# A change to a kernel

A Trainium2 kernel in raw Bass. Each change is traced through the code before it is run; then its result is given, and at the end why.

## The inputs

From the reference program:

~~~python
kernel_name = 'mk_decoder_postln_d2_seqx_r4_19e76b'
~~~

The reference program's inputs, by name, type and shape:

~~~text
x: float32 [4, 512, 512]
fside_BxS2xS2_0: float32 [4, 512, 512]
ctx_1024: float32 [4, 512, 256]
L0_attn_in_proj_w: float32 [2048, 512]
L0_attn_conv_w: float32 [1024, 4]
L0_attn_conv_b: float32 [1024]
L0_attn_x_proj_w: float32 [160, 1024]
L0_attn_dt_proj_w: float32 [1024, 128]
L0_attn_dt_proj_b: float32 [1024]
L0_attn_A_log: float32 [1024, 16]
L0_attn_D: float32 [1024]
L0_attn_out_proj_w: float32 [512, 1024]
L0_ffn_w_gate: float32 [2048, 512]
L0_ffn_w_up: float32 [2048, 512]
L0_ffn_w_down: float32 [512, 2048]
L1_attn_mu_x: float32 [512]
L1_attn_Wx1: float32 [512, 160]
L1_attn_Wx2: float32 [5, 32, 512]
L1_attn_Wr: float32 [512, 256]
L1_attn_Ww1: float32 [512, 64]
L1_attn_Ww2: float32 [64, 256]
L1_attn_bw: float32 [256]
L1_attn_Wk: float32 [512, 256]
L1_attn_Wv: float32 [512, 512]
L1_attn_Wg: float32 [512, 512]
L1_attn_bonus: float32 [32, 8]
L1_attn_gn_w: float32 [16]
L1_attn_gn_b: float32 [16]
L1_attn_Wo: float32 [512, 512]
L1_xattn_in_proj_w: float32 [512, 256]
L1_xattn_conv_w: float32 [512, 1, 4]
L1_xattn_conv_b: float32 [512]
L1_xattn_x_proj_w: float32 [48, 512]
L1_xattn_dt_proj_w: float32 [512, 16]
L1_xattn_dt_proj_b: float32 [512]
L1_xattn_A_log: float32 [512, 16]
L1_xattn_D: float32 [512]
L1_ffn_Wr: float32 [512, 8]
L1_ffn_Wg: float32 [8, 512, 352]
L1_ffn_Wu: float32 [8, 512, 352]
L1_ffn_Wd: float32 [8, 352, 512]
L1_ffn_Sg: float32 [512, 1408]
L1_ffn_Su: float32 [512, 1408]
L1_ffn_Sd: float32 [1408, 512]
L1_ffn_Wsg: float32 [512, 1]
~~~

## The kernel

This version passes the check below. Parts that the changes do not touch are left out, as marked.

~~~python
from contextlib import ExitStack, contextmanager
from itertools import zip_longest
import concourse.bass as bass
from concourse import mybir
F32 = mybir.dt.float32
BF16 = mybir.dt.bfloat16
ALU = mybir.AluOpType
ACT = mybir.ActivationFunctionType
AX = mybir.AxisListType
P = 128
T = 512
KM = 4
B = 4
NST = 16
GRP = 4
# ... lines 16 to 23 left out
J1, KI1, TR1 = 4, 2, 16
FFN_TILES = 16
NEXP, FEXP = 8, 352
# ... lines 27 to 41 stand in the diff
W_MIX = W_FFN + hidden_slots(FFN_TILES)
W_WO = W_MIX + 8
W_PREP0 = W_WO + 2
W_MOE = W_PREP0 + 5
NSLOTS = W_MOE + hidden_slots(MOE_TILES)
PARAMS = {}
# ... lines 48 to 55 left out
def expert_pieces(tile):
    cuts, pieces = {0, P}, []
# ... lines 58 to 68 left out
class WeightStream:
    def __init__(self, source, ring, landed, used, first, skip=None):
        self.source, self.ring, self.landed, self.used = source, ring, landed, used
        self.first = first
# ... lines 73 to 98 left out
    def tell(self, product):
        if self.owed:
            product.then_inc(self.used, self.owed)
            self.owed = 0
class WeightSplitter:
# ... lines 104 to 122 left out
    def rest_part(self, pe, n, ident, minus):
        before = sum(self.by_pe(i) for i in range(n))
# ... lines 125 to 127 left out
        for c in range(3):
            at = slice(c * T, (c + 1) * T)
# ... lines 130 to 132 left out
    def take_rest(self, act, n):
        act.wait_ge(self.rest, sum(self.by_pe(i) for i in range(n + 1)))
        act.activation(self.parts[n % SPLIT_RING][:, 1, :], self.banks.rearrange("p c t -> p (c t)"), ACT.Copy).then_inc(self.low_act, 1)
# ... lines 136 to 147 left out
    def high_part(self, act, n):
# ... lines 149 to 151 left out
        act.activation(self.parts[n % SPLIT_RING][:, 0, :], self.whole[n % SPLIT_RING], ACT.Copy).then_inc(self.high_done, 1)
# ... lines 153 to 158 left out
def high(x):
    flat = x.bitcast(BF16)
    if len(x.shape) == 3:
        return flat.rearrange("p k (t two) -> p k t two", two=2)[:, :, :, 1]
    return flat.rearrange("p (t two) -> p t two", two=2)[:, :, 1]
# ... lines 164 to 167 left out
def product(k, pe, out, w, at, m, x_hi, x_lo, start, stop, rows=P, tell=False):
    rows = rows if isinstance(rows, slice) else slice(0, rows)
    w_hi, w_lo = w[rows, 0, at:at + m], w[rows, 1, at:at + m]
    mm = pe.matmul(out, w_hi, x_hi, start=start, stop=False)
    if tell:
        k.w.tell(mm)
    pe.matmul(out, w_hi, x_lo, start=False, stop=False)
    return pe.matmul(out, w_lo, x_hi, start=False, stop=stop)
def stream_block(k, sp, slots_end, last=NSLOTS):
    k.w.load_until(sp, slots_end, RING - 1, last)
def prepare_scan(nc, k, which, slot, last, residual=None, residual_src=None, weights=None, weights_src=None):
    J, KI, TR = ((J0, KI0, TR0), (J1, KI1, TR1))[which]
    xin = (k.xn, k.ctxT)[which]
    xlo = k.xn_lo[:, 0:KI, :]
    ylo = k.y_lo[:, 0:J, :]
    y, dt, dtx = (k.y0, k.dt0, k.dtx0) if which == 0 else (k.y1, k.dt1, k.dtx1)
    NM = J0 if which == 1 else 0
    tiles_per_slot = 3 if which == 0 else J
    low_slot, dt_slot = (slot + 3, slot + 4) if which == 0 else (slot + 2, slot + 2)
    gate_slots = (slot + 1, slot + 4, slot + 6)
    mixer_slots = (slot + 3, slot + 5, slot + 7)
    first_bank = 4 * which
    cw, cb, dtb = ((k.cw0, k.cb0, k.dtb0), (k.cw1, k.cb1, k.dtb1))[which]
    with ExitStack() as ctx:
        def sem(name):
            return k.sem(f"prep{which}_{name}")
        padded, proj, copied, tap, conv, th, xs = [sem(n) for n in ("padded", "proj", "copied", "tap", "conv", "th", "xs")]
        ts_mm, bcs_mm, ts_in, bcs_in = [sem(n) for n in ("ts_mm", "bcs_mm", "ts_in", "bcs_in")]
        dtp, absd, zread = [sem(n) for n in ("dtp", "absd", "zread")]
# ... lines 197 to 203 stand in the diff
        tt = [scratch[:, 2572 + i * T:2572 + (i + 1) * T] for i in range(2)]
        ts = scratch[0:TR, 7168:7168 + T]
        ts_lo = halves(k.hh[0][0:TR, 0:T // 2])
        bcs = k.scan_rows
        ym_lo = halves(k.dt0[:, 0:4, :].rearrange("p j t -> p (j t)")).rearrange("p (j t) -> p j t", t=T)
        rlo = halves(k.held[:, 0:2, :].rearrange("p j t -> p (j t)")).rearrange("p (j t) -> p j t", t=T)
        gt = [k.held[:, 2 + i, :] for i in range(2)]
        half = J // 2
        dt_banks = (0, 1, 2, 3) if which == 0 else (4, 5)
        def dt_bank(j):
# ... lines 214 to 219 stand in the diff
            k.w.load_until(sp, slot + 1, RING - 1, last)
            if which == 1:
                sp.dma_start(residual, residual_src).then_inc(res_in, 16)
                sp.dma_start(weights, weights_src).then_inc(weights_in, 16)
            stream_block(k, sp, slot + (5 if which == 0 else 8), last)
            if which == 1:
                sp.wait_ge(weights_in, 16)
        @blk.tensor
        def _(pe):
            wts = [None]
            def project(j):
                if j % tiles_per_slot == 0:
                    wts[0] = k.w.wait(pe, slot + j // tiles_per_slot)
                at = (j % tiles_per_slot) * KI * P
# ... lines 234 to 239 left out
                if j % tiles_per_slot == tiles_per_slot - 1 or j == J - 1:
                    k.w.done()
            def gate(j):
                wt = k.w.wait(pe, gate_slots[j // 3])
# ... lines 244 to 247 left out
                for c in range(KM):
                    if j == 0:
                        pe.wait_ge(gsplit, c + 1)
                    mm = product(k, pe, gate_bank(j), wt, ((j % 3) * KM + c) * P, P, high(residual[:, c, :]), rlo[:, c, :],
                                 c == 0, c == KM - 1, tell=(c == 0))
                mm.then_inc(gproj, 1)
            def mix(j):
                wt = k.w.wait(pe, mixer_slots[j // 3])
                pe.wait_ge(msplit, j + 1)
                for m in range(KM):
                    product(k, pe, k.ps[:, m, :], wt, ((j % 3) * KM + m) * P, P, high(k.y0[:, j, :]), ym_lo[:, j, :],
                            j == 0, j == J0 - 1, tell=True)
            for j in range(J):
                if j >= 4:
                    pe.wait_ge(copied, j - 3)
                project(j)
            if NM:
# ... lines 265 to 267 left out
            wt = k.w.wait(pe, low_slot)
            width = TR + 2 * NST
            for c in range(J):
                pe.wait_ge(ysplit, c + 1)
                mm = product(k, pe, k.ps[0:TR, 4, :], wt, c * width, TR, high(y[:, c, :]), ylo[:, c, :], c == 0, c == J - 1,
                             tell=(c == 0))
            mm.then_inc(ts_mm, 1)
            for c in range(J):
                mm = product(k, pe, k.ps[0:2 * NST, 5, :], wt, c * width + TR, 2 * NST, high(y[:, c, :]), ylo[:, c, :],
                             c == 0, c == J - 1)
# ... lines 278 to 280 left out
            if NM:
                mix(0)
            wt = k.w.wait(pe, dt_slot)
            at = 0 if low_slot != dt_slot else J * width
            pe.wait_ge(tsplit, 1)
            for j in range(J):
                if which == 1 and j == 1:
                    pe.wait_ge(bcs_in, 1)
                if j >= len(dt_banks):
                    pe.wait_ge(zread, j + 1 - len(dt_banks))
# ... lines 291 to 298 stand in the diff
                k.w.done()
                gate(5)
                k.w.done()
                mix(3)
                gate(6)
                mix(4)
                gate(7)
                mix(5)
                k.w.done(2)
                mix(6)
                mix(7)
                k.w.done()
        @blk.scalar
        def _(act):
            def copy_x(j):
                act.wait_ge(proj, j + 1)
                if j >= 2:
                    act.wait_ge(conv, 3 * (j - 1))
                act.activation(hp[j % 2][:, 3:515], k.ps[:, first_bank + j % 4, :], ACT.Copy).then_inc(copied, 1)
            def first_tap(j):
# ... lines 319 to 321 left out
                act.activation(v[j % 3], hp[j % 2][:, 0:T], ACT.Identity, bias=cb[:, j:j + 1],
                               scale=cw[:, 4 * j:4 * j + 1]).then_inc(tap, 1)
# ... lines 324 to 328 left out
            def gate_tanh(j):
                act.wait_ge(gproj, j + 1)
                if j >= 2:
                    act.wait_ge(mgate, j - 1)
                act.activation(gt[j % 2], gate_bank(j), ACT.Tanh, scale=0.5).then_inc(gth, 1)
            act.wait_ge(padded, 1)
            for j in range(J):
                copy_x(j)
                if j >= 2:
                    silu_tanh(j - 2)
                first_tap(j)
            silu_tanh(J - 2)
            if NM:
                gate_tanh(0)
            silu_tanh(J - 1)
            if NM:
# ... lines 345 to 347 left out
            act.activation(ts, k.ps[0:TR, 4, :], ACT.Copy).then_inc(ts_in, 1)
            act.wait_ge(bcs_mm, 1)
            act.activation(bcs, k.ps[0:2 * NST, 5, :], ACT.Copy).then_inc(bcs_in, 1)
            for j in range(J):
                act.wait_ge(dtp, j + 1)
                act.activation(dt[:, j, :], dt_bank(j), ACT.Abs, bias=dtb[:, j:j + 1]).then_inc(absd, 1)
            for i in range(2):
                act.wait_ge(absd, (i + 1) * half)
                act.activation(dt[:, i * half:(i + 1) * half, :], dt[:, i * half:(i + 1) * half, :], ACT.Exp, scale=-1.0).then_inc(spexp, 1)
            for j in range(3, NM):
                gate_tanh(j)
# ... lines 359 to 364 stand in the diff
                pool.wait_ge(mgate, j + 1)
                low(pool, ym_lo[:, j, :], k.y0[:, j, :]).then_inc(msplit, 1)
            pool.tensor_copy(k.spread.rearrange("p (n c) -> p n c", c=32),
                             k.ident[0:32, 0:32, None].broadcast_to([32, 2 * NST, 32])).then_inc(spread, 1)
            for j in range(J):
                pool.wait_ge(xs, j + 1)
                low(pool, ylo[:, j, :], y[:, j, :]).then_inc(ysplit, 1)
            for j in range(NM):
                mixer_low(j)
        @blk.vector
        def _(dve):
            def finish_x(j):
                dve.wait_ge(th, j + 1)
                dve.scalar_tensor_tensor(out=y[:, j, :], in0=tt[j % 2], scalar=1.0, in1=v[j % 3],
                                         op0=ALU.add, op1=ALU.mult).then_inc(xs, 1)
            def gate(j):
                dve.wait_ge(gth, j + 1)
                dve.scalar_tensor_tensor(out=gt[j % 2], in0=gt[j % 2], scalar=1.0, in1=gate_bank(j),
                                         op0=ALU.add, op1=ALU.mult).then_inc(gdone, 1)
# ... lines 384 to 390 left out
            for j in range(J):
                dve.wait_ge(tap, j + 1)
                for c in range(1, 4):
                    if c > 1:
                        dve.wait_ge(conv, 3 * j + c - 1)
                    dve.scalar_tensor_tensor(out=v[j % 3], in0=hp[j % 2][:, c:c + T], scalar=cw[:, 4 * j + c:4 * j + c + 1],
                                             in1=v[j % 3], op0=ALU.mult, op1=ALU.add).then_inc(conv, 1)
                if j >= 1:
                    finish_x(j - 1)
                if NM and j == 1:
                    dve.wait_ge(res_in, 16)
                    for c in range(KM):
                        low(dve, rlo[:, c, :], residual[:, c, :]).then_inc(gsplit, 1)
            finish_x(J - 1)
            for j in range(min(NM, 3)):
# ... lines 406 to 408 left out
            for j in range(J):
                dve.wait_ge(absd, j + 1)
# ... lines 411 to 416 stand in the diff
                dve.wait_ge(zread, (i + 1) * half)
                dve.tensor_tensor(dt[:, part, :], dt[:, part, :], dtx[:, part, :], ALU.add).then_inc(dtsum, 1)
                if which == 1:
                    dve.wait_ge(dtsum, i + 1)
                    dve.tensor_tensor(dtx[:, part, :], dt[:, part, :], y[:, part, :], ALU.mult)
def hidden_and_scan(nc, k, tag, tiles, slot, which, gated, last, splitter=None):
    J = None if which is None else (J0, J1)[which]
    if which is not None:
        y, dt, dtx, rate, skip = (k.y0, k.dt0, k.dtx0, k.a0, k.d0) if which == 0 else (k.y1, k.dt1, k.dtx1, k.a1, k.d1)
# ... lines 426 to 431 stand in the diff
            return k.sem(f"{tag}_{name}")
        if splitter:
            splitter.begin([sem(n) for n in splitter.SEMAPHORES])
        def split_now(step, lag=0):
            if not splitter or step >= blocks:
                return []
            count = len(splitter.slots)
            first, end = [at * (count + 2) // blocks for at in (step, step + 1)]
# ... lines 440 to 446 stand in the diff
        t2 = k.moe_t if gated else k.ffn_t
# ... lines 448 to 462 stand in the diff
            return states(s).rearrange("p (n t) -> p n t", n=GRP)
        def weight_pieces(jt):
            return expert_pieces(jt) if jt < ROUTED else [(0, P, NEXP)]
        @blk.sync
        def _(sp):
            stream_block(k, sp, slot + (hidden_slots(tiles) if tiles else 0), last)
            if splitter:
# ... lines 470 to 480 stand in the diff
                at = slice(32 * (s % 4), 32 * (s % 4) + 32)
                pe.matmul(dt_bank, k.headmean[at, :], dt[at, s // 4, :], start=True, stop=True).then_inc(dt_mm, 1)
            def spread_dtx(s):
                if s >= 1:
                    pe.wait_ge(inp, s)
                at = slice(32 * (s % 4), 32 * (s % 4) + 32)
                if which == 0:
                    pe.wait_ge(dtx_in, s // 4 + 1)
                    source = k.dtx_now[at, s // 4 % 2, :]
                else:
                    source = dtx[at, s // 4, :]
                pe.matmul(dtx_bank, k.headmean[at, :], source, start=True, stop=True).then_inc(dtx_mm, 1)
            def reduce_quad(j):
# ... lines 494 to 501 stand in the diff
                                       start=(n == 0), stop=(n == GRP - 1), skip_group_check=True)
                mm.then_inc(reduced, 1)
            def gate(jt):
                wt = k.w.wait(pe, slot + jt)
                if jt >= 2:
                    pe.wait_ge(silu, jt - 1)
                for c in range(KM):
                    mm = product(k, pe, gate_bank(jt), wt, c * P, P, high(k.xr[:, c, :]), xlo[:, c, :], c == 0, c == KM - 1,
                                 tell=(c == 0))
                mm.then_inc(gate_mm, 1)
            def up(jt):
                wt = k.w.wait(pe, slot + jt)
                if jt >= 2:
                    pe.wait_ge(hid, jt - 1)
                for c in range(KM):
                    mm = product(k, pe, up_bank(jt), wt, (KM + c) * P, P, high(k.xr[:, c, :]), xlo[:, c, :], c == 0, c == KM - 1)
                mm.then_inc(up_mm, 1)
# ... lines 519 to 550 stand in the diff
                spread_dt(1)
            for step in range(steps):
                if step + 1 < blocks:
                    spread_dtx(step + 1)
                if step + 2 < blocks:
                    spread_dt(step + 2)
                if step + 1 < tiles:
# ... lines 558 to 562 left out
                if step % 4 == 0 and 4 <= step <= blocks:
                    reduce_quad(step // 4 - 1)
                if LAG <= step + 1 < pieces + LAG:
                    down_piece(step + 1 - LAG)
                if step + 1 < tiles:
# ... lines 568 to 576 stand in the diff
                    act.wait_ge(scanned, s - 1)
                for n in range(GRP):
                    a = act.activation(k.da[s % 2][:, n, 1:T], dt_bank[:, 1:T], ACT.Exp, scale=rate[:, GRP * s + n:GRP * s + n + 1])
                a.then_inc(decay, 1)
            def gate_tanh(jt):
                act.wait_ge(gate_mm, jt + 1)
                if jt >= 2:
# ... lines 584 to 594 stand in the diff
                if step + 1 < blocks:
                    decays(step + 1)
                if step + 1 < tiles:
# ... lines 598 to 601 left out
                    if n is not None:
                        splitter.high_part(act, n)
        @blk.vector
# ... lines 605 to 612 stand in the diff
            def inputs_of(j):
                dve.tensor_tensor(k.dtx_now[:, j % 2, :], dt[:, j, :], y[:, j, :], ALU.mult).then_inc(dtx_in, 1)
            def scan(s):
                dve.wait_ge(decay, s + 1)
                dve.wait_ge(inp, s + 1)
                dve.tensor_tensor_scan(states(s), k.da[s % 2][:, :, :].rearrange("p n t -> p (n t)"), states(s), 0.0,
                                       ALU.mult, ALU.add).then_inc(scanned, 1)
            def finish_y(j):
                dve.wait_ge(reduced, j + 1)
                dve.scalar_tensor_tensor(out=y[:, j, :], in0=y[:, j, :], scalar=skip[:, j:j + 1], in1=y_bank,
                                         op0=ALU.mult, op1=ALU.add).then_inc(yout, 1)
            def silu_gate(jt):
                dve.wait_ge(th, jt + 1)
                dve.scalar_tensor_tensor(out=t2[jt % 2], in0=t2[jt % 2], scalar=1.0, in1=gate_bank(jt),
                                         op0=ALU.add, op1=ALU.mult).then_inc(silu, 1)
            def times_up(jt):
# ... lines 629 to 635 stand in the diff
                h = held[:, jt % HELD, :]
                dve.wait_ge(hid, jt + 1)
                for a, b, e in weight_pieces(jt):
                    op = dve.tensor_tensor(h[a:b, :], h[a:b, :], k.gates[a:b, e, :], ALU.mult)
                op.then_inc(weighted, 1)
            def low_part(jt):
                dve.wait_ge(weighted if gated else hid, jt + 1)
                low(dve, held_lo[jt % HELD], held[:, jt % HELD, :]).then_inc(hidlo, 1)
            def take_down(p):
# ... lines 645 to 660 stand in the diff
                    scan(step)
                    for n in split_now(step, 1):
                        if not splitter.by_pe(n):
                            splitter.low_part(dve, n)
                if step + 1 < blocks:
                    inputs(step + 1)
                if LAG <= step < pieces + LAG:
                    take_down(step - LAG)
                if step % 4 == 1 and 5 <= step <= blocks + 1:
                    finish_y(step // 4 - 1)
                if step < tiles:
                    silu_gate(step)
                    times_up(step)
                if gated and step < tiles:
                    times_weight(step)
                if step < tiles:
# ... lines 677 to 680 left out
        def _(pool):
            for s in range(blocks):
                pool.wait_ge(scanned, s + 1)
                pool.tensor_tensor(quartet(s), quartet(s), k.out_rows, ALU.mult).then_inc(read, 1)
def layer_norm(nc, k, tag, parts, slots_end, last, store=None, load=None, ranges=()):
    with ExitStack() as ctx:
        def sem(name):
            return k.sem(f"{tag}_{name}")
# ... lines 689 to 722 left out
        def _(act):
            for h in range(2):
                for pair in range(2):
                    act.wait_ge(cent, 2 * h + pair + 1)
                    act.activation(half(k.xr, h, pair), half(k.xc, h, pair), ACT.Square).then_inc(sq, 1)
# ... lines 728 to 732 left out
            for h in range(2):
                act.wait_ge(ln, h + 1)
                act.activation(factor[h], factor[h], ACT.Exp, scale=-0.5).then_inc(rs, 1)
        @blk.vector
        def _(dve):
            for h in range(2):
                for pair in range(2):
                    dve.tensor_tensor(half(k.xc, h, pair), half(parts, h, pair), half(k.xr, h, pair), ALU.add).then_inc(res, 1)
            for h in range(2):
                dve.wait_ge(mean, h + 1)
                for pair in range(2):
                    dve.tensor_tensor(half(k.xc, h, pair), half(k.xc, h, pair), over(mean_bank[h]), ALU.subtract).then_inc(cent, 1)
            for dst, src in ranges:
                dve.tensor_reduce(dst, src, AX.X, ALU.max, apply_absolute_value=True).then_inc(ranged, 1)
            for h in range(2):
                dve.wait_ge(rs, h + 1)
                for pair in range(2):
                    dve.tensor_tensor(half(k.xr, h, pair), half(k.xc, h, pair), over(factor[h]), ALU.mult).then_inc(out, 1)
def quant_linear(nc, k, tag, kt, xt, wt, w_range, hidden, slots_end, last):
    with ExitStack() as ctx:
        def sem(name):
            return k.sem(f"{tag}_{name}")
# ... lines 755 to 776 left out
        def _(dve):
# ... lines 778 to 802 left out
            for s in range(2):
# ... lines 804 to 807 left out
                dve.tensor_scalar(q1[:, rows, :], q1[:, rows, :], -QMAX, ROUND, ALU.max, ALU.add).then_inc(q, 1)
# ... lines 809 to 816 left out
            if hidden:
                dve.wait_ge(hth, 1)
                dve.scalar_tensor_tensor(out=A[:, 0:2, :], in0=A[:, 0:2, :], scalar=1.0, in1=H[:, 0:2, :],
                                         op0=ALU.add, op1=ALU.mult).then_inc(hact, 1)
# ... lines 821 to 824 left out
        def _(act):
# ... lines 826 to 829 left out
            for c in range(kt):
                act.activation(ws[:, c, :], wt[:, c, :], ACT.Copy, scale=col(4)[:, c:c + 1]).then_inc(smooth_w, 1)
            for s in range(2):
                for c in range(kt):
                    act.wait_ge(back, s * kt + c + 1)
                    act.activation(qT[:, s, c, :], psb[:, 4 * s + c, 0:T], ACT.Copy).then_inc(copied, 1)
            act.wait_ge(scale_bc, 1)
            act.activation(k.row[:], k.ps[:, 4, :], ACT.Copy).then_inc(bc_copied, 1)
            if hidden:
                act.wait_ge(out, 2)
                act.activation(A[:, 0:2, :], H[:, 0:2, :], ACT.Tanh, scale=0.5).then_inc(hth, 1)
# ... lines 841 to 866 left out
def mix_inputs(nc, k, slot, last):
    with ExitStack() as ctx:
# ... lines 869 to 874 left out
        def _(dve):
            dve.tensor_scalar(k.delta[:, :, 0:1], k.xr[:, :, 0:1], -1.0, None, ALU.mult).then_inc(dl, 1)
            for c in range(KM + 1):
                if c < KM:
                    dve.tensor_tensor(k.delta[:, c, 1:T], k.xr[:, c, 0:T - 1], k.xr[:, c, 1:T], ALU.subtract).then_inc(dl, 1)
                if c >= 1:
                    dve.wait_ge(dl, c + 1)
                    dve.scalar_tensor_tensor(out=k.mx[0][:, c - 1, :], in0=k.delta[:, c - 1, :], scalar=k.mu[:, c - 1:c],
                                             in1=k.xr[:, c - 1, :], op0=ALU.mult, op1=ALU.add).then_inc(mixed, 1)
# ... lines 884 to 892 left out
        def _(pe):
            wt = k.w.wait(pe, slot)
# ... lines 895 to 907 left out
def mix_projections(nc, k, slot, last):
    with ExitStack() as ctx:
        mus, mult, added, msplit, outp, taken, lowr, lsplit, gth, gdone = [
            k.sem(f"mixp_{n}") for n in ("mus", "mult", "added", "msplit", "outp", "taken", "lowr", "lsplit", "gth", "gdone")]
# ... lines 912 to 917 left out
        def _(pe):
            def free_bank(n):
                if n >= 4:
                    pe.wait_ge(taken, n - 3)
                return k.ps[:, 4 + n % 4, :]
            slots = (slot, slot + 1, slot + 2, slot + 3, slot + 5)
            def mixes(i):
                wt = k.w.wait(pe, slots[i])
# ... lines 926 to 932 left out
            for i in range(5):
                if i + 1 < 5 and i != 3:
                    mixes(i + 1)
                wt = k.w.wait(pe, slots[i])
# ... lines 937 to 950 left out
                for o in range(2 if i in (0, 2) else 4):
                    if o == 2:
                        wt = k.w.wait(pe, slots[i] + 1)
                        if i == 3:
                            mixes(4)
                    at = 512 + (o % 2) * KM * P if o < 2 else (o - 2) * KM * P
# ... lines 957 to 963 left out
        def _(dve):
            def gates():
                for o in range(4):
                    dve.wait_ge(gth, o + 1)
                    dve.scalar_tensor_tensor(out=k.gg[:, o, :], in0=k.gg[:, o, :], scalar=1.0, in1=k.ps[:, 4 + (11 + o) % 4, :],
                                             op0=ALU.add, op1=ALU.mult).then_inc(gdone, 1)
# ... lines 970 to 983 left out
        def _(pool):
            for i in range(5):
                for f in range(KM):
                    pool.wait_ge(mult, i * KM + f + 1)
                    pool.tensor_tensor(k.mx[i % 2][:, f, :], k.mx[i % 2][:, f, :], k.xr[:, f, :], ALU.add).then_inc(added, 1)
        @blk.scalar
        def _(act):
            dst = [k.rr[:, 0, :], k.rr[:, 1, :], None, k.ew[:, 0, :], k.ew[:, 1, :], k.kk[:, 0, :], k.kk[:, 1, :]]
            dst += [k.vv[:, o, :] for o in range(4)]
            for n in range(15):
                act.wait_ge(outp, n + 1)
                bank = k.ps[:, 4 + n % 4, :]
                if n == 2:
                    act.activation(k.lowrank[:], bank[0:64, :], ACT.Tanh).then_inc(lowr, 1)
                    act.wait_ge(lowr, 1)
                    act.activation(k.junk[:, 0:1], k.eps[:, 0:1], ACT.Copy).then_inc(taken, 1)
                elif n in (3, 4):
                    act.activation(dst[n], bank, ACT.Exp, bias=k.bw[:, n - 3:n - 2]).then_inc(taken, 1)
                elif n < 11:
                    act.activation(dst[n], bank, ACT.Copy).then_inc(taken, 1)
                else:
                    act.activation(k.gg[:, n - 11, :], bank, ACT.Tanh, scale=0.5).then_inc(gth, 1)
def mix_scan(nc, k, slots_end, last):
# ... lines 1007 to 1013 stand in the diff
        NB = len(kvb)
        def read_states(engine, g, a, b):
            quartet = lambda region: region.rearrange("p (v t) -> p v t", v=4)[:, a:b, :]
            return engine.tensor_tensor(quartet(kvb[g % NB]), quartet(k.hh[g % 2][:, 0:2048]),
                                        k.rr[:, g // 4, None, :].broadcast_to([P, b - a, T]), ALU.mult)
# ... lines 1019 to 1022 left out
        def _(act):
            for q in range(2):
                for i in range(4):
                    a = act.activation(k.da[q][:, i, 1:T], k.ew[:, q, 1:T], ACT.Exp, scale=-1.0)
                a.then_inc(decay, 1)
            for c in range(KM):
                act.activation(k.offset[:, c, :], k.gg[:, c, :], ACT.Copy, scale=k.gnb[:, c:c + 1])
                act.activation(k.gg[:, c, :], k.gg[:, c, :], ACT.Copy, scale=k.gnw[:, c:c + 1]).then_inc(scaled, 1)
        @blk.gpsimd
        def _(pool):
            pool.memset(k.hh[0][:, 0:1], 0.0)
            pool.memset(k.hh[1][:, 0:1], 0.0).then_inc(zero, 1)
            pool.wait_ge(zero, 1)
# ... lines 1036 to 1042 stand in the diff
                low(dve, k.vv_lo[:, m, :], k.vv[:, m, :]).then_inc(vsplit, 1)
            for q in range(2):
                dve.scalar_tensor_tensor(out=k.rbk[:, q, :], in0=k.rr[:, q, :], scalar=k.bonus[:, q:q + 1], in1=k.kk[:, q, :],
# ... lines 1046 to 1049 left out
            for g in range(G):
# ... lines 1051 to 1055 left out
                                  k.kk[:, q, None, :].broadcast_to([P, 4, T]), ALU.mult).then_inc(kv, 1)
                dve.wait_ge(kv, g + 1)
# ... lines 1058 to 1067 stand in the diff
            for c in range(KM):
                dve.wait_ge(bv, c + 1)
                dve.wait_ge(red, KM + c + 1)
                dve.tensor_tensor(k.oo[:, c, :], k.oo[:, c, :], k.ps[:, c, :], ALU.add).then_inc(osum, 1)
        @blk.tensor
        def _(pe):
            def spread(g):
# ... lines 1075 to 1078 left out
                for i in range(4):
                    sel = k.key_rows_b[32 * i:32 * i + 32, q, :]
                    row = slice(32 * i, 32 * i + 32)
                    mm = pe.matmul(k.ps[:, 4 + i, :], sel, high(k.vv[row, m, :]), start=True, stop=False)
# ... lines 1083 to 1086 left out
            spread(0)
            spread(1)
            for g in range(G):
                q, m = divmod(g, 4)
                if g + 2 < G:
                    spread(g + 2)
                if g == G - 1:
                    pe.wait_ge(rb, 2)
                    pe.wait_ge(kv, G)
                    for half in range(2):
                        mm = pe.matmul(k.ps[:, 4, :], k.key_sum[half], k.rbk[:, half, :], start=(half == 0), stop=(half == 1))
# ... lines 1098 to 1105 stand in the diff
def mix_output(nc, k, slot, last):
    with ExitStack() as ctx:
        mean, cent, sq, var, ln, rs, gat, nrm, out, gsplit = [
# ... lines 1109 to 1116 left out
        def _(pe):
# ... lines 1118 to 1124 left out
            for c in range(KM):
                if c % 2 == 0:
                    wt = k.w.wait(pe, slot + c // 2)
# ... lines 1128 to 1134 left out
        def _(dve):
# ... lines 1136 to 1142 left out
            for c in range(KM + 1):
# ... lines 1144 to 1146 left out
                if c >= 1:
                    dve.wait_ge(nrm, c)
                    dve.tensor_tensor(o[:, c - 1, :], o[:, c - 1, :], k.offset[:, c - 1, :], ALU.add).then_inc(out, 1)
# ... lines 1150 to 1155 left out
        def _(act):
            for c in range(KM):
                act.wait_ge(cent, c + 1)
                act.activation(k.xc[:, c, :], o[:, c, :], ACT.Square).then_inc(sq, 1)
# ... lines 1160 to 1164 left out
            act.activation(k.row[:], k.row[:], ACT.Exp, scale=-0.5).then_inc(rs, 1)
def finish_mixer1(nc, k, slots_end, last):
    with ExitStack() as ctx:
# ... lines 1168 to 1179 left out
        def _(act):
            for c in range(4):
                act.wait_ge(turned, c + 1)
                act.activation(k.xc[:, c, :], k.ps[:, c, :], ACT.Tanh, scale=0.5).then_inc(th, 1)
        @blk.vector
        def _(dve):
            for c in range(4):
                dve.wait_ge(th, c + 1)
                dve.scalar_tensor_tensor(out=k.xc[:, c, :], in0=k.xc[:, c, :], scalar=1.0, in1=k.ps[:, c, :],
                                         op0=ALU.add, op1=ALU.mult).then_inc(zg, 1)
# ... lines 1190 to 1192 left out
def route(nc, k, slots_end, last):
    with ExitStack() as ctx:
# ... lines 1195 to 1221 left out
        def _(dve):
# ... lines 1223 to 1251 left out
            dve.tensor_scalar(buf(9, 9)[:, :, NEXP:NEXP + 1], buf(8, 1), 1.0, 0.5, ALU.add, ALU.mult).then_inc(gates, 1)
        @blk.scalar
        def _(act):
            lg = k.ps[:, 0, 0:64].rearrange("p (c e) -> p c e", c=4)
            act.wait_ge(ex, 1)
            act.activation(buf(8, 1), lg[:, :, NEXP:NEXP + 1], ACT.Tanh, scale=0.5).then_inc(sgd, 1)
            act.activation(buf(0), buf(0), ACT.Exp).then_inc(exd, 1)
            for e in range(NEXP + 1):
                act.wait_ge(gmm, e + 1)
                act.activation(k.gates[:, e, :], k.ps[:, 1 + e % 4, :], ACT.Copy).then_inc(gcopy, 1)
# ... lines 1262 to 1315 left out
def decoder(nc, xT, guwT, ctxT, wstream, params, squares, out):
    with ExitStack() as ctx:
# ... lines 1318 to 1324 left out
        tiles = lambda reg, a, n: reg[:, a:a + n * T].rearrange("p (j t) -> p j t", t=T)
        k.y0, k.held, k.dt0, k.dtx0 = [tiles(r0, i * 4096, 8) for i in range(4)]
# ... lines 1327 to 1340 left out
        k.xr, k.xc = [sb(n, [P, KM, T]) for n in ("xr", "xc")]
# ... lines 1342 to 1356 left out
        k.held_lo = [held_ctx[:, i, :] for i in range(CHUNK)] + [held_more[:, i, :] for i in range(CHUNK)]
# ... lines 1358 to 1362 left out
        k.scan_rows = k.hh[0][0:2 * NST, 256:256 + T]
        k.spread = k.hh[0][0:2 * NST, 768:768 + 8 * P]
        k.in_rows, k.out_rows = [tiles(k.bc, i * 2048, GRP) for i in range(2)]
# ... lines 1366 to 1374 left out
        def param(name):
            at, n = PARAMS[name]
# ... lines 1377 to 1383 left out
        k.ps = ctx.enter_context(nc.psum_tensor("ps", [P, 8, T], F32))[:, :, :]
        @contextmanager
        def cleared(weights_from=None, skip=None):
            with ExitStack() as own:
                held, outer = [], k.sem
                def sem(name):
                    held.append(own.enter_context(nc.semaphore(name)))
                    return held[-1]
# ... lines 1392 to 1414 left out
        k.sem = None
# ... lines 1416 to 1462 left out
def _slots(np, i):
    def pad(*parts):
        s = np.zeros((P, SLOT), np.float32)
        at = 0
        for p in parts:
            s[:p.shape[0], at:at + p.shape[1]] = p
            at += p.shape[1]
# ... lines 1470 to 1480 left out
    def hidden(g, u, d):
        n = g.shape[1] // P
        a = np.zeros((hidden_slots(n), P, SLOT), np.float32)
        for j in range(n):
            a[j, :, 0:KM * P] = _tiles(np, g[:, j * P:(j + 1) * P], KM, 1)
# ... lines 1486 to 1492 stand in the diff
    wx2 = i["L1_attn_Wx2"]
    def at_rows(n):
# ... lines 1495 to 1553 left out
~~~

## The check

Each version is built for the chip and then run in the instruction-level simulator with its race detector on. The run must end, and the outputs must be finite and agree with the reference within bounds. A version can fail by a data race, a semaphore race, a deadlock, NaN or inf, wrong values, a read of memory that it has not written, or a refusal by the build. The simulator fills memory that was never written with NaN and refuses most reads of bytes that still belong to an earlier tile. The race detector takes semaphore waits and drains, with what follows from them, as order. Queue order serves between TensorE's matmuls and transposes, except in the row-tile case below; on another engine it does not order a compute instruction's write after an earlier compute instruction's read, whatever the distance. It also counts as data races, when nothing orders them, two engines on one PSUM bank and 32-partition quadrant, reads included; two matmuls from different row tiles of one tiling mode into one bank and quadrant; and two Pool instructions in which different Q7 cores both read or both write the same 16 partitions, the cores being counted from each operand's start partition. A wait on an engine's compute instruction covers its earlier compute instructions. Most reads of SBUF or PSUM bytes last written under another tensor's name are refused, padding included.

## Change 1, to the kernel above

~~~diff
--- before.py
+++ after.py
@@ -27,15 +27,23 @@
 MOE_TILES = 33
 ROUTED = NEXP * FEXP // P
 CHUNK = 4
-LAG = CHUNK + 1
+def first_chunk(tiles):
+    return (tiles - 1) % CHUNK + 1
+def lag(tiles):
+    return first_chunk(tiles) + 1
+def chunk_of(tiles, j):
+    return (j - first_chunk(tiles)) // CHUNK + 1
+def chunk_tiles(tiles, q):
+    end = first_chunk(tiles) + q * CHUNK
+    return range(max(end - CHUNK, 0), end)
 def down_pieces(tiles):
-    return KM * -(-tiles // CHUNK)
+    return KM * (chunk_of(tiles, tiles - 1) + 1)
 def hidden_slots(tiles):
-    return tiles + -(-(down_pieces(tiles) - max(tiles - LAG, 0)) // 3)
+    return tiles + -(-(down_pieces(tiles) - tiles + lag(tiles)) // 3)
 def down_place(tiles, p):
-    first = max(tiles - LAG, 0)
+    first = tiles - lag(tiles)
     if p < first:
-        return p + LAG, 2 * KM * P
+        return p + lag(tiles), 2 * KM * P
     return tiles + (p - first) // 3, (p - first) % 3 * KM * P
 W_PREP1 = 0
 W_FFN = W_PREP1 + 8
@@ -197,7 +205,7 @@
         spexp, spln, dtsum = [sem(n) for n in ("spexp", "spln", "dtsum")]
         xsplit, ysplit, tsplit = [sem(n) for n in ("xsplit", "ysplit", "tsplit")]
         gproj, gth, gdone, gsplit, mgate, msplit = [sem(n) for n in ("gproj", "gth", "gdone", "gsplit", "mgate", "msplit")]
-        res_in, weights_in, spread = sem("res_in"), sem("weights_in"), sem("spread")
+        res_in, weights_in, spread, row_mm, row_in = [sem(n) for n in ("res_in", "weights_in", "spread", "row_mm", "row_in")]
         scratch = k.bc[:, :]
         hp = [scratch[:, i * 516:i * 516 + 515] for i in range(2)]
         v = [scratch[:, 1036 + i * T:1036 + (i + 1) * T] for i in range(3)]
@@ -214,6 +222,10 @@
             return k.ps[:, dt_banks[j % len(dt_banks)], :]
         def gate_bank(j):
             return k.ps[:, 6 + j % 2, :]
+        def row_bank(r):
+            return k.ps[:, 4 + r % (2 if NM else 4), :]
+        def rows_of(r):
+            return (k.in_rows, k.out_rows)[r // GRP][:, r % GRP, :]
         blk = ctx.enter_context(nc.Block())
         @blk.sync
         def _(sp):
@@ -291,8 +303,17 @@
                 mm = product(k, pe, dt_bank(j), wt, at + j * P, P, high(ts), ts_lo, True, True, rows=TR, tell=(j == 0))
                 mm.then_inc(dtp, 1)
             k.w.done()
+            pe.wait_ge(spread, 1)
+            pe.wait_ge(bcs_in, 1)
             if NM:
                 gate(3)
+                pe.wait_ge(zread, J)
+            for r in range(2 * GRP):
+                free = 2 if NM else 4
+                if r >= free:
+                    pe.wait_ge(row_in, r + 1 - free)
+                pe.matmul(row_bank(r), k.spread[:, P * r:P * r + P], bcs, start=True, stop=True).then_inc(row_mm, 1)
+            if NM:
                 mix(1)
                 gate(4)
                 mix(2)
@@ -359,6 +380,10 @@
             for i in range(2):
                 act.wait_ge(spexp, i + 1)
                 act.activation(dt[:, i * half:(i + 1) * half, :], dt[:, i * half:(i + 1) * half, :], ACT.Ln, bias=1.0).then_inc(spln, 1)
+            if NM:
+                for r in range(2 * GRP):
+                    act.wait_ge(row_mm, r + 1)
+                    act.activation(rows_of(r), row_bank(r), ACT.Copy, scale=16.0).then_inc(row_in, 1)
         @blk.gpsimd
         def _(pool):
             def mixer_low(j):
@@ -411,6 +436,9 @@
                 dve.tensor_scalar(dtx[:, j, :], dt_bank(j), dtb[:, j:j + 1], 0.0, ALU.add, ALU.max).then_inc(zread, 1)
             for j in range(3, NM):
                 gate(j)
+            for r in range(0 if NM else 2 * GRP):
+                dve.wait_ge(row_mm, r + 1)
+                dve.tensor_scalar(rows_of(r), row_bank(r), 16.0, None, ALU.mult).then_inc(row_in, 1)
             for i in range(2):
                 part = slice(i * half, (i + 1) * half)
                 dve.wait_ge(spln, i + 1)
@@ -426,6 +454,7 @@
     blocks = 0 if J is None else 4 * J
     pieces = down_pieces(tiles) if tiles else 0
     NB = len(k.states)
+    LAG = lag(tiles) if tiles else 0
     steps = max(blocks + 2, pieces + LAG)
     with ExitStack() as ctx:
         def sem(name):
@@ -440,7 +469,7 @@
             return [n - lag for n in range(first, end) if 0 <= n - lag < count]
         gate_mm, up_mm, th, silu, hid, weighted = [sem(n) for n in ("gate_mm", "up_mm", "th", "silu", "hid", "weighted")]
         hidlo, xsplit, down, taken = [sem(n) for n in ("hidlo", "xsplit", "down", "taken")]
-        row_mm, row_in, dt_mm, dtx_mm, decay = [sem(n) for n in ("row_mm", "row_in", "dt_mm", "dtx_mm", "decay")]
+        dt_mm, dtx_mm, decay = [sem(n) for n in ("dt_mm", "dtx_mm", "decay")]
         dtx_in = sem("dtx_in")
         inp, scanned, read, reduced, yout = [sem(n) for n in ("inp", "scanned", "read", "reduced", "yout")]
         blk = ctx.enter_context(nc.Block())
@@ -448,15 +477,15 @@
         xlo = k.moe_xlo if gated else k.ffn_xlo
         held, held_lo = k.held, k.held_lo
         HELD = 2 * CHUNK
-        dt_bank, dtx_bank, y_bank, down_bank = [k.ps[:, i, :] for i in (0, 1, 2, 7)]
+        dt_bank, dtx_bank, y_bank = [k.ps[:, i, :] for i in range(3)]
+        def last_chunk(p):
+            return p >= pieces - KM
+        def down_bank(p):
+            return k.ps[:, 3 + p % KM if last_chunk(p) else 7, :]
         def gate_bank(jt):
             return k.ps[:, 3 + jt % 2, :]
         def up_bank(jt):
             return k.ps[:, 5 + jt % 2, :]
-        def row_bank(r):
-            return k.ps[:, (2, 7)[r % 2], :]
-        def rows_of(r):
-            return (k.in_rows, k.out_rows)[r // GRP][:, r % GRP, :]
         def states(s):
             return k.states[s % NB]
         def quartet(s):
@@ -470,11 +499,6 @@
                 splitter.move(sp)
         @blk.tensor
         def _(pe):
-            def spread_row(r):
-                if r >= 2:
-                    pe.wait_ge(row_in, r - 1)
-                pe.matmul(row_bank(r), k.spread[:, P * r:P * r + P], k.scan_rows,
-                          start=True, stop=True).then_inc(row_mm, 1)
             def spread_dt(s):
                 if s >= 1:
                     pe.wait_ge(decay, s)
@@ -494,8 +518,6 @@
                 pe.wait_ge(read, 4 * j + 4)
                 if j >= 1:
                     pe.wait_ge(yout, j)
-                else:
-                    pe.wait_ge(row_in, 2 * GRP)
                 for n in range(GRP):
                     for i in range(4):
                         mm = pe.matmul(y_bank[32 * i:32 * i + 32, :], k.headmean[:, 0:32], quartet(4 * j + i)[:, n, :],
@@ -519,32 +541,23 @@
             def down_piece(p):
                 at_slot, at = down_place(tiles, p)
                 wt = k.w.wait(pe, slot + at_slot)
-                first = p // KM * CHUNK
-                n = min(CHUNK, tiles - first)
-                pe.wait_ge(hidlo, first + n)
-                if p >= 1:
+                chunk = chunk_tiles(tiles, p // KM)
+                pe.wait_ge(hidlo, chunk[-1] + 1)
+                if p >= 1 and not last_chunk(p):
                     pe.wait_ge(taken, p)
-                elif blocks:
-                    pe.wait_ge(row_in, 2 * GRP)
-                for r in range(n):
-                    j = (first + r) % HELD
-                    mm = product(k, pe, down_bank, wt, at + r * P, P, high(held[:, j, :]), held_lo[j], r == 0, r == n - 1,
+                for r, j in enumerate(chunk):
+                    j %= HELD
+                    mm = product(k, pe, down_bank(p), wt, at + r * P, P, high(held[:, j, :]), held_lo[j], r == 0, r == len(chunk) - 1,
                                  tell=(r == 0))
                 mm.then_inc(down, 1)
                 if at_slot >= tiles and (p == pieces - 1 or down_place(tiles, p + 1)[0] != at_slot):
                     k.w.done()
             if blocks:
-                for r in range(GRP):
-                    spread_row(r)
                 spread_dt(0)
                 spread_dtx(0)
             if tiles:
                 pe.wait_ge(xsplit, KM)
                 gate(0)
-            if blocks:
-                for r in range(GRP, 2 * GRP):
-                    spread_row(r)
-            if tiles:
                 up(0)
                 k.w.done()
             if blocks:
@@ -568,9 +581,6 @@
                     k.w.done()
         @blk.scalar
         def _(act):
-            def copy_row(r):
-                act.wait_ge(row_mm, r + 1)
-                act.activation(rows_of(r), row_bank(r), ACT.Copy, scale=16.0).then_inc(row_in, 1)
             def decays(s):
                 act.wait_ge(dt_mm, s + 1)
                 if s >= 2:
@@ -584,11 +594,7 @@
                     act.wait_ge(hid, jt - 1)
                 act.activation(t2[jt % 2], gate_bank(jt), ACT.Tanh, scale=0.5).then_inc(th, 1)
             if blocks:
-                for r in range(GRP):
-                    copy_row(r)
                 decays(0)
-                for r in range(GRP, 2 * GRP):
-                    copy_row(r)
             if tiles:
                 gate_tanh(0)
             for step in range(steps):
@@ -605,8 +611,6 @@
         def _(dve):
             def inputs(s):
                 dve.wait_ge(dtx_mm, s + 1)
-                if s == 0:
-                    dve.wait_ge(row_in, 2 * GRP)
                 if s >= NB:
                     dve.wait_ge(reduced, (s - NB) // 4 + 1)
                 dve.tensor_tensor(quartet(s), dtx_bank[:, None, :].broadcast_to([P, GRP, T]), k.in_rows, ALU.mult).then_inc(inp, 1)
@@ -629,7 +633,7 @@
                 dve.wait_ge(silu, jt + 1)
                 dve.wait_ge(up_mm, jt + 1)
                 if jt >= HELD:
-                    dve.wait_ge(down, KM * ((jt - HELD) // CHUNK) + KM)
+                    dve.wait_ge(down, KM * chunk_of(tiles, jt - HELD) + KM)
                 dve.scalar_tensor_tensor(out=held[:, jt % HELD, :], in0=t2[jt % 2], scalar=0.5, in1=up_bank(jt),
                                          op0=ALU.mult, op1=ALU.mult).then_inc(hid, 1)
             def times_weight(jt):
@@ -645,16 +649,16 @@
                 m = p % KM
                 dve.wait_ge(down, p + 1)
                 if p < KM:
-                    dve.tensor_copy(k.xc[:, m, :], down_bank).then_inc(taken, 1)
+                    dve.tensor_copy(k.xc[:, m, :], down_bank(p)).then_inc(taken, 1)
                 else:
                     dve.wait_ge(taken, p + 1 - KM)
-                    dve.tensor_tensor(k.xc[:, m, :], k.xc[:, m, :], down_bank, ALU.add).then_inc(taken, 1)
+                    dve.tensor_tensor(k.xc[:, m, :], k.xc[:, m, :], down_bank(p), ALU.add).then_inc(taken, 1)
+            if which == 0:
+                inputs_of(0)
             if tiles:
                 for c in range(KM):
                     low(dve, xlo[:, c, :], k.xr[:, c, :]).then_inc(xsplit, 1)
             if blocks:
-                if which == 0:
-                    inputs_of(0)
                 inputs(0)
             for step in range(steps):
                 if step < blocks:
@@ -1007,7 +1011,7 @@
     with ExitStack() as ctx:
         rb, rz, decay, vb, kv, scanned, prod, red, zero, vsplit = [
             k.sem(f"mixs_{n}") for n in ("rb", "rz", "decay", "vb", "kv", "scanned", "prod", "red", "zero", "vsplit")]
-        bon, bv, osum, scaled, last_prod = [k.sem(f"mixs_{n}") for n in ("bon", "bv", "osum", "scaled", "last_prod")]
+        bon, bv, osum, scaled, own_prod = [k.sem(f"mixs_{n}") for n in ("bon", "bv", "osum", "scaled", "own_prod")]
         blk = ctx.enter_context(nc.Block())
         G = 8
         kvb = [k.bc[:, at:at + 2048] for at in (0, 2048, 6144)]
@@ -1036,7 +1040,7 @@
             pool.wait_ge(rz, 1)
             for g in range(G):
                 pool.wait_ge(scanned, g + 1)
-                read_states(pool, g, 0, 4 if g < G - 1 else 2).then_inc(prod, 1)
+                read_states(pool, g, 0, 2).then_inc(prod, 1)
         @blk.vector
         def _(dve):
             for m in range(KM):
@@ -1058,10 +1062,11 @@
                 dve.wait_ge(decay, q + 1)
                 if g >= 2:
                     dve.wait_ge(prod, g - 1)
+                    dve.wait_ge(own_prod, g - 1)
                 dve.tensor_tensor_scan(k.hh[g % 2][:, 1:2049], k.da[q][:, :, :].rearrange("p v t -> p (v t)"), kvb[g % NB], 0.0,
                                        ALU.mult, ALU.add).then_inc(scanned, 1)
-            dve.wait_ge(scanned, G)
-            read_states(dve, G - 1, 2, 4).then_inc(last_prod, 1)
+                dve.wait_ge(scanned, g + 1)
+                read_states(dve, g, 2, 4).then_inc(own_prod, 1)
             dve.wait_ge(bon, 1)
             for c in range(KM):
                 dve.tensor_tensor(k.oo[:, c, :], k.vv[:, c, :], k.ps[:, 4, :], ALU.mult).then_inc(bv, 1)
@@ -1098,8 +1103,8 @@
                     mm.then_inc(bon, 1)
                 pe.wait_ge(prod, g + 1)
                 for i in range(4):
-                    if g == G - 1 and i == 2:
-                        pe.wait_ge(last_prod, 1)
+                    if i == 2:
+                        pe.wait_ge(own_prod, g + 1)
                     mm = pe.matmul(k.ps[32 * i:32 * i + 32, m, :], k.key_sum[q][:, 0:32], kvb[g % NB][:, i * T:(i + 1) * T],
                                    start=(q == 0), stop=(q == 1), skip_group_check=True)
                 mm.then_inc(red, 1)
@@ -1486,7 +1491,7 @@
             a[j, :, KM * P:2 * KM * P] = _tiles(np, u[:, j * P:(j + 1) * P], KM, 1)
         for p in range(down_pieces(n)):
             slot, at = down_place(n, p)
-            for r, j in enumerate(range(p // KM * CHUNK, min((p // KM + 1) * CHUNK, n))):
+            for r, j in enumerate(chunk_tiles(n, p // KM)):
                 a[slot, :, at + r * P:at + (r + 1) * P] = d[j * P:(j + 1) * P, p % KM * P:(p % KM + 1) * P]
         return list(a)
     s += hidden(i["L0_ffn_w_gate"].T, i["L0_ffn_w_up"].T, i["L0_ffn_w_down"].T)
~~~

### Trace

Step 1. The hunks in order.
- Layout helpers: LAG becomes `lag(tiles)`, and the short chunk comes first. This touches `down_pieces`, `hidden_slots` and `down_place`.
- `prepare_scan` semaphores: adds `row_mm` and `row_in`.
- `row_bank` (banks 4,5 with NM, else 4..7) and `rows_of` (`k.in_rows`, `k.out_rows` in `k.bc`).
- PE in `prepare_scan`: waits on `spread` and `bcs_in`, then eight row matmuls placed between gate(3) and mix(1).
- ACT in `prepare_scan`: eight row copies after the Ln loop, for NM.
- DVE in `prepare_scan`: eight row copies for which == 0.
- `hidden_and_scan`: row spreading and its waits removed, down banks 3..6 for the last chunk, chunk indices, and an earlier `inputs_of(0)`.
- `mix_scan`: each group's state read is split between Pool and DVE, with `own_prod`.
- `_slots`: host packing uses `chunk_tiles`.

Step 2. Is the weight layout consistent? For 16 tiles first_chunk is 4, lag 5, pieces 16, slots 16+ceil(5/3)=18. For 33 tiles first_chunk is 1, lag 2, chunk_of(33,32)=31//4+1=8, pieces 36, slots 33+ceil(5/3)=35. Here down_place(33,0) is slot 2, p=30 is slot 32, p=31 is slot 33, and p=35 is slot 34. The kernel issues piece p at PE step p+lag-1, whose gate tile is p+lag, the same slot. Host packing iterates the same `chunk_tiles`. chunk_of(33,0) = (-1)//4+1 = 0. The layout agrees.

Step 3. Can the last chunk's banks 3..6 collide with gate and up? For 33 tiles pieces 32..35 wait `hidlo >= 33`. That DVE increment follows `hid` 33, which follows the DVE reads of gate and up banks, and those follow `th` from ACT. All tiles are finished with banks 3..6. Each of the four pieces has its own bank, so dropping the `taken` wait is covered. For 16 tiles pieces 12..15 wait hidlo 16, with the same result. `take_down` still waits `down >= p+1`.

Step 4. HELD reuse: jt >= 8 waits `down >= 4*chunk_of(jt-8)+4`. For 33 tiles jt=8 replaces tile 0, chunk 0, needing down 4, which piece 3 gives at PE step 4. jt=9 replaces tile 1, chunk 1, needing down 8: piece 7 at PE step 8. PE at step 8 waits taken 7, from DVE step 8, ahead of DVE step 9. This does not cycle.

Step 5. Do the rows overwrite live scratch? `in_rows` and `out_rows` cover columns 0..4095 of `k.bc`, over hp, v and tt (0..3595). The copies wait `row_mm`. PE issues the rows after it passed `ysplit >= J`, which stands on Pool after `xs` J, which stands on DVE's last `finish_x`, which waited the last `th`. ACT's reads of hp and v and DVE's reads of tt are therefore earlier through waits. `ts` at 7168 lies clear.

Step 6. Row operands and banks. `bcs` is `k.scan_rows`, written by ACT and waited as `bcs_in`. `k.spread` is written by Pool and waited as `spread`. Both have 32 partitions. For which == 0, banks 4 and 5 held ts and bcs, read by ACT before `bcs_in`. For which == 1, banks 4 and 5 held dt products; `pe.wait_ge(zread, J)` covers DVE's read, and DVE waited `absd`, which covers ACT's read. The banks are ordered.

Step 7. Does which == 0 progress? PE sends rows 0..3, then row 4 waits `row_in >= 1`. DVE reaches its row loop after the `zread` loop, since `range(3, NM)` is empty. Row 4 is released, and so on to row 7 waiting row_in 4. It ends.

Step 8. Does which == 1 progress? NM is J0, and the printed mixes and gates run to 7, so NM is 8. PE runs:
`gate(3)`, `pe.wait_ge(zread, J)`, then the loop with `free = 2`. Rows 0 and 1 go out. Row 2 executes `pe.wait_ge(row_in, r + 1 - free)`, that is row_in >= 1. Only after row 7 come `mix(1)` and `gate(4)`.

`row_in` is incremented for NM only by ACT's `act.activation(rows_of(r), row_bank(r), ACT.Copy, scale=16.0).then_inc(row_in, 1)`; the DVE loop is `range(0 if NM else 2 * GRP)`, empty. Where does ACT reach that line? Its stream is the Abs loop, the Exp loop, then
`for j in range(3, NM): gate_tanh(j)`, then the Ln loop, then the row copies.

gate_tanh(3) waits `gproj >= 4`, met by gate(3). gate_tanh(4) waits `act.wait_ge(gproj, j + 1)`, gproj >= 5. `gproj` rises once per PE `gate(j)`; gates 0..3 give 4, and the fifth is `gate(4)`, which stands behind the row loop on PE.

Step 9. Can anything break that cycle? Some early gate calls are in left-out lines, but gate(3) to gate(7) are printed explicitly, so the left-out ones can only be gates 0..2. An engine's stream meets its waits in order, so ACT cannot pass gate_tanh(4) to reach the copy, and PE cannot pass row 2. ACT waits for PE's gate(4); PE waits for ACT's copy of row 0. In the earlier code no row matmul stood between gate(3) and gate(4), so no such circle existed. DVE also stops, in `gate(4)` on `gth`. The cycle holds on every schedule.

Step 10. `mix_scan`: the DVE read of group g waits `scanned g+1`, and the scan at g >= 2 waits both prod and own_prod at g-1, covering hh reuse. PE waits `prod` for i = 0,1 and `own_prod` from i = 2. The `kvb` reuse after three groups has its wait in left-out lines. Pool takes value rows 0..1 and DVE 2..3, which are disjoint columns. No fault shows here.

Step 11. Whether code between a preparation and its scan writes `k.bc` columns 0..4095 stands in left-out lines; the verdict does not need it. The one certain fault is the circle in `prepare_scan(1)`: PE at row 2 on `row_in`, ACT at gate_tanh(4) on `gproj`. It depends on no timing, and nothing printed before it fails. The forecast is a hang in that block.

Verdict before the run: it deadlocks (chance of passing: 3 in 100).

### Result

The version deadlocked.

~~~text
DeadlockException: Deadlock detected!
simulate(): machine quiescent with 41 timeline(s) still parked — deadlock:
  core 0 I-2573: parked on SemWait { wait: SyncWait { sync_type: semaphore, id: 188, ant_name: Some("w_used"), wait_mode: sem_ge_imm, wait_value: Some(4), wait_reg: None }, receive_overhead_ns: 0 }
  core 0 I-2736: parked on SemWait { wait: SyncWait { sync_type: semaphore, id: 219, ant_name: Some("prep1_row_in"), wait_mode: sem_ge_imm, wait_value: Some(1), wait_reg: None }, receive_overhead_ns: 29 }
  core 0 I-2960: parked on SemWait { wait: SyncWait { sync_type: semaphore, id: 209, ant_name: Some("prep1_gproj"), wait_mode: sem_ge_imm, wait_value: Some(5), wait_reg: None }, receive_overhead_ns: 4 }
  core 0 I-3011: parked on SemWait { wait: SyncWait { sync_type: semaphore, id: 213, ant_name: Some("prep1_mgate"), wait_mode: sem_ge_imm, wait_value: Some(5), wait_reg: None }, receive_overhead_ns: 35 }
[cut]
~~~

## Trying a fix

Steps 8 and 9 found this: PE is parked on `prep1_row_in` >= 1 and ACT on `prep1_gproj` >= 5. ACT must copy the rows before any tanh that needs `gate(4)`. Moving its copies ahead of `gate_tanh(3)` supplies that and leaves PE's order alone.

~~~diff
--- before.py
+++ after.py
@@ -376,4 +376,8 @@
                 act.wait_ge(absd, (i + 1) * half)
                 act.activation(dt[:, i * half:(i + 1) * half, :], dt[:, i * half:(i + 1) * half, :], ACT.Exp, scale=-1.0).then_inc(spexp, 1)
+            if NM:
+                for r in range(2 * GRP):
+                    act.wait_ge(row_mm, r + 1)
+                    act.activation(rows_of(r), row_bank(r), ACT.Copy, scale=16.0).then_inc(row_in, 1)
             for j in range(3, NM):
                 gate_tanh(j)
@@ -381,8 +385,4 @@
                 act.wait_ge(spexp, i + 1)
                 act.activation(dt[:, i * half:(i + 1) * half, :], dt[:, i * half:(i + 1) * half, :], ACT.Ln, bias=1.0).then_inc(spln, 1)
-            if NM:
-                for r in range(2 * GRP):
-                    act.wait_ge(row_mm, r + 1)
-                    act.activation(rows_of(r), row_bank(r), ACT.Copy, scale=16.0).then_inc(row_in, 1)
         @blk.gpsimd
         def _(pool):
~~~

PE reaches row 0 after `gate(3)` and `zread` J. DVE's `zread` loop needs only `absd` and stands before its `gate(3)`, so no later tanh is needed. ACT then releases rows 2 to 7, and PE goes on to `gate(4)`. The copies keep their `row_mm` waits, so banks and scratch stay ordered. The remaining risk is a left-out writer of `k.bc` between preparation and scan, or a fault that the hang hid in a later block. Chance of passing: 83 in 100.

The patched version passed the check.

The run confirms that the patched block ends and that the outputs pass; the patched version was not run on a chip. The circle is cured, with all eight row matmuls kept. The cause's "ACT must copy the rows before any tanh that needs `gate(4)`" holds only for PE's order as it stands: if `gate(4)` were issued ahead of the rows, the copies could follow `gate_tanh(4)`. That move alone would be no cure, because ACT's copies behind the whole tanh loop would then wait at `gate_tanh(5)` for a `gate(5)` still queued behind the rows. `gate_tanh(3)` does not need the copies, yet now stands behind all eight.

## Why change 1 failed

The deciding rule comes from the code: each stream meets its waits in program order, and here each needs an increment behind the other's wait. A chip would hang too: the Trainium skill's page on debugging hangs names unsatisfiable semaphore waits as a cause. Not run there. Before the change no row matmul or row copy stood in this block, so PE's path to `gate(4)` did not depend on work behind ACT's tanh loop.

The trace in hindsight. Step 8 decided it, with Step 9 closing the circle. Step 9's claim that DVE stops on `gth` is not shown in the cut message. Step 9 inferred that the left-out gates are 0 to 2, and `gproj` stopping short of 5 fits. Step 10 rested on left-out lines for `kvb` reuse, and Step 11 left later writes to `k.bc` open. The deadlock itself does not settle those; the patched version keeps both places and passes the simulator.

To carry over. When a block of instructions that waits for another engine is inserted between two steps of an existing handshake, find where the other engine's stream issues the releasing increment, and check that no wait ahead of it needs, directly or through a third engine, work now queued behind the new block's wait.
